# A change to a kernel

A Trainium2 kernel in raw Bass. Each change is traced through the code before it is run; then its result is given, and at the end why.

## The inputs

From the reference program:

~~~python
kernel_name = 'mk_conv_seq_d2_conv_nchw192_r2_f984e7'
~~~

The reference program's inputs, by name, type and shape:

~~~text
x: float32 [32, 96, 56, 56]
L0_conv_wg1: float32 [32, 96]
L0_conv_bn2_g: float32 [32]
L0_conv_bn2_b: float32 [32]
L0_conv_bn2_m: float32 [32]
L0_conv_bn2_v: float32 [32]
L0_conv_wg2: float32 [32, 32]
L0_conv_bg2: float32 [32]
L0_conv_beta: float32 [1]
L0_conv_w1d: float32 [96, 96, 3]
L0_conv_b1d: float32 [96]
L0_conv_bn1_g: float32 [96]
L0_conv_bn1_b: float32 [96]
L0_conv_bn1_m: float32 [96]
L0_conv_bn1_v: float32 [96]
L1_conv_w1: float32 [24, 96]
L1_conv_gamma: float32 [24]
L1_conv_beta: float32 [24]
L1_conv_running_mean: float32 [24]
L1_conv_running_var: float32 [24]
L1_conv_w2: float32 [864, 24]
L1_conv_b2: float32 [864]
L1_conv_bias: float32 [96]
~~~

## The kernel

This version passes the check below. Parts that the changes do not touch are left out, as marked.

~~~python
from contextlib import ExitStack
import concourse.bass as bass
from concourse import mybir
NIMG, C, H, W = 32, 96, 56, 56
HW = H * W
P = 128
QUAD = 32
PER = C // QUAD
GROUP = P // QUAD
NGROUP = NIMG // GROUP
TILES = NGROUP * PER
DCT = 7
BLK = H // DCT
CELLS = DCT * DCT
NF = 32
RED = 24
HID = 32
TAPS = 4
LEFT_UP, UP, RIGHT_UP, LEFT = 0, 1, 2, 3
EPS = 1e-05
ROUND = 12582912.0
PAD = W
BANK = 512
IN_BUFS = 9
OUT_BUFS = 4
FIRST_ROWS = (20, 18, 18, 0)
ROWS = (27, 18, 11, 0)
TAIL_ROWS = (24, 16, 9, 7)
LAST_ROWS = (22, 17, 10, 7)
AHEAD_FOLD = 6
BANK_A, BANK_B, BANK_D, BANK_S = 0, 2, 4, 7
D_FIRST = BANK // W
D_EDGE = BANK - D_FIRST * W
AHEAD = 5
QUARTER = HW // 4
GATE_HALF = QUARTER // 2
ARRAY_CELLS = ((0, 2), (0, 2), (0, 2))
FOLDED_1 = (4, 7)
ARRAY_AT = (BANK_D * BANK, (BANK_D + 1) * BANK, (BANK_D + 2) * BANK)
HEAD_PART = 5
ONCE = (4, 5)
E_GATE1 = 0
E_GATE2 = E_GATE1 + NF
E_CHAN = E_GATE2 + NF
E_GATE = E_CHAN + 5
E_HID = E_GATE + 6
E_END = E_HID + 4
N_ONES = 0
N_SHIFT = N_ONES + NF
N_TRI = N_SHIFT + 2 * NF
N_EDGE = N_TRI + NF
N_CHAN = N_EDGE + 2
N_BASIS = N_CHAN + C
N_TAP = N_BASIS + CELLS
N_END = N_TAP + TAPS * C
W_QUARTER = 0
W_IDENT = W_QUARTER + GROUP
W_BIAS = W_IDENT + P
W_MIX = W_BIAS + PER
W_HIDE = W_MIX + PER * C
W_IMAGE = W_HIDE + HID
W_PICK = W_IMAGE + GROUP
W_SPREAD = W_PICK + (2 * PER - 1) * QUAD
W_END = W_SPREAD + PER * P
S_MIXED = 0
S_TOTAL = S_MIXED + GROUP
S_HIDDEN = S_TOTAL + GROUP
S_TAPS = S_HIDDEN + GROUP
S_SPREAD = S_TAPS + TAPS * GROUP
S_MASK = S_SPREAD + PER * TAPS * GROUP
S_FILT = S_MASK + GROUP
S_GATE2 = S_FILT + PER * CELLS
S_SUM = S_GATE2 + 1
S_BOUNDS = S_SUM + 1
S_LATER = S_BOUNDS + 2
S_ABOVE = S_LATER + C
S_END = S_ABOVE + C
def tail(k):
    return k >= TILES - AHEAD_FOLD
def split(k):
    if k == 0:
        return FIRST_ROWS
    if not tail(k):
        return ROWS
    return TAIL_ROWS if k + 1 < TILES else LAST_ROWS
def top_b(k):
    return split(k)[0]
def top_a(k):
    return top_b(k) + split(k)[1]
def top_p(k):
    return top_a(k) + split(k)[2]
def chunks(rows):
    return [(0, (rows + 1) // 2), ((rows + 1) // 2, rows)]
def build(nc, x, early, narrow, wide, out):
    fp32 = mybir.dt.float32
    ALU = mybir.AluOpType
    ACT = mybir.ActivationFunctionType
    AX = mybir.AxisListType
# ... lines 99 to 101 left out
    with ExitStack() as ctx:
        def sb(name, shape):
            return ctx.enter_context(nc.sbuf_tensor(name, shape, fp32))
        def sem(name):
            return ctx.enter_context(nc.semaphore(name))
# ... lines 107 to 112 left out
        gate_in = sb("gate_in", [P, E_HID - E_GATE2])
        early_sb = sb("early_sb", [C, E_END - E_GATE2])
        narrow_sb = sb("narrow_sb", [NF, N_END])
        wide_sb = sb("wide_sb", [P, W_END])
        zeros = sb("zeros", [P, BANK])
        stats = sb("stats", [P, 2, PER, CELLS])
        sums = sb("sums", [P, 2 * PER])
        by_image = sb("by_image", [P, 2, PER, GROUP])
        lift = sb("lift", [C, GROUP])
        total = sb("total", [C, GROUP])
        hidden = sb("hidden", [HID, GROUP])
        taps = sb("taps", [C, TAPS, GROUP])
        spread = sb("spread", [P, PER * TAPS, GROUP])
        coef = sb("coef", [P, 2, PER, TAPS])
        diag = sb("diag", [P, 2, TAPS, P])
        edges = sb("edges", [P, 3, H])
        expo = sb("expo", [P, 1])
        rs_chan = sb("rs_chan", [C, 1])
        rs_gate = sb("rs_gate", [P, 1])
        rs_hid = sb("rs_hid", [HID, 1])
        a_chan = sb("a_chan", [C, 1])
        b_chan = sb("b_chan", [C, 1])
        a_gate = sb("a_gate", [P, 1])
        b_gate = sb("b_gate", [P, 1])
        a_hid = sb("a_hid", [HID, 1])
# ... lines 138 to 145 left out
        hit = sb("hit", [NF, C])
        chosen = sb("chosen", [NF, PER, QUAD])
        chosen_rows = sb("chosen_rows", [NF, PER, GROUP, QUAD])
        w_gate2 = gate_in[:, 0:NF]
        gate_par = gate_in[:, E_GATE - E_GATE2:E_HID - E_GATE2]
# ... lines 151 to 160 left out
        w_mix = wide_sb[:, W_MIX:W_HIDE].rearrange("p (t c) -> p t c", t=PER)
# ... lines 162 to 164 left out
        image_of = wide_sb[:, W_IMAGE:W_PICK]
# ... lines 166 to 168 left out
        banks = ctx.enter_context(nc.psum_tensor("banks", [P, 8, BANK], fp32))
        def two_banks(bank, rows):
            first = (rows + 1) // 2
            return banks[:, bank:bank + 2, :].rearrange("p b f -> p (b f)")[:, BANK - first * W:BANK + (rows - first) * W]
        def acc_a(k):
            return two_banks(BANK_A, top_p(k) - top_a(k))
        def acc_b(k):
            return two_banks(BANK_B, top_a(k) - top_b(k))
        def acc_d(k, first, end):
            return banks[:, BANK_D:BANK_S, :].rearrange("p b f -> p (b f)")[:, D_EDGE + first * W:D_EDGE + end * W]
        gate_out = banks[:, BANK_A:BANK_B, :].rearrange("p b f -> p (b f)")[:, BANK - GATE_HALF:BANK + GATE_HALF]
        def array_cells_of(j):
            first, end = ARRAY_CELLS[j]
            return banks[:, :, :].rearrange("p b f -> p (b f)")[:, ARRAY_AT[j]:ARRAY_AT[j] + (end - first) * W]
        small = banks[:, BANK_S, :]
        p_mixed = small[0:C, S_MIXED:S_TOTAL]
# ... lines 185 to 187 left out
        p_spread = small[:, S_SPREAD:S_MASK].rearrange("p (a n) -> p a n", n=GROUP)
# ... lines 189 to 195 left out
        def grid(k):
            return xin[:, k % IN_BUFS, :].rearrange("p (r c) -> p r c", c=W)
        def result(k):
            return xout[:, k % OUT_BUFS, :].rearrange("p (r c) -> p r c", c=W)
        def above_rows(k, first, end):
            return xin[:, k % IN_BUFS, first * W:end * W]
        def part_own(k):
            n = (H - top_p(k)) * (W - 1)
            flat = halves[:, k % 2, :, :].rearrange("p a f -> p (a f)")
            return [flat[:, i * n:(i + 1) * n].rearrange("p (r c) -> p r c", c=W - 1) for i in range(2)]
        def part_scaled_of(k):
            n = (H - top_p(k)) * (W - 1)
            flat = halves[:, k % 2, :, :].rearrange("p a f -> p (a f)")
            return flat[:, 2 * n:3 * n].rearrange("p (r c) -> p r c", c=W - 1)
        def weight(k, which):
            return coef[:, k // PER % 2, k % PER, which:which + 1]
        def window(first, end, which):
            rows = slice(first + 1, end + 1) if which == LEFT else slice(first, end)
            if which == RIGHT_UP:
                return rows, slice(1, W), slice(0, W - 1)
            return rows, slice(0, W - 1), slice(1, W)
# ... lines 217 to 220 left out
        wide_in = sem("wide_in")
# ... lines 222 to 245 left out
        later_mm = sem("later_mm")
        chosen_done = sem("chosen_done")
        rows_chosen = sem("rows_chosen")
        filt_mm = sem("filt_mm")
        mask_set = sem("mask_set")
        once_folded = sem("once_folded")
        twice_folded = sem("twice_folded")
        thrice_folded = sem("thrice_folded")
        cells_done = sem("cells_done")
        weighed = sem("weighed")
        summed = sem("summed")
        sums_done = sem("sums_done")
        total_mm = sem("total_mm")
        lift_done = sem("lift_done")
        total_done = sem("total_done")
        hidden_mm = sem("hidden_mm")
        hidden_done = sem("hidden_done")
        taps_mm = sem("taps_mm")
        gained_done = sem("gained_done")
        spread_mm = sem("spread_mm")
        spread_done = sem("spread_done")
        coef_done = sem("coef_done")
        diag_done = sem("diag_done")
        seeded_a = sem("seeded_a")
        seeded_b = sem("seeded_b")
        seeded_d = sem("seeded_d")
        conv_a = sem("conv_a")
        conv_b = sem("conv_b")
        a_out = sem("a_out")
        b_out = sem("b_out")
        tap0_done = sem("tap0_done")
        d_half = sem("d_half")
        part_seeded = sem("part_seeded")
# ... lines 279 to 284 left out
        edge_begun = sem("edge_begun")
        edge_out = sem("edge_out")
        block = ctx.enter_context(nc.Block())
        @block.sync
        def _(sp):
            sp.dma_start(gate_one[:, :], early.rearrange("(q j t) e -> q j (t e)", j=1, t=PER).broadcast_to(
                [QUAD, GROUP, PER * E_END])).then_inc(gate_one_in, 16)
            sp.dma_start(wide_sb[:, 0:W_BIAS], wide[:, 0:W_BIAS]).then_inc(ident_in, 16)
            for t in range(PER):
                sp.dma_start(image0[:, t, :], x_image0[t]).then_inc(image0_in[t], 16)
            def load(k, first=0, end=H):
                return sp.dma_start(xin[:, k % IN_BUFS, PAD + first * W:PAD + end * W],
                                    x_tiles[k // PER, k % PER][:, first * W:end * W])
            def store(k, first=0, end=H):
                sp.dma_start(out_tiles[k // PER, k % PER][:, first * W:end * W],
                             xout[:, k % OUT_BUFS, first * W:end * W]).then_inc(stored[k % OUT_BUFS], 16)
# ... lines 301 to 303 left out
            load(2, HEAD_PART * BLK, H).then_inc(loaded[2], 16)
            sp.dma_start(wide_sb[:, W_BIAS:W_END], wide[:, W_BIAS:W_END]).then_inc(wide_in, 16)
            for k in range(PER, IN_BUFS):
                load(k).then_inc(loaded[k], 16)
            for k in range(TILES - 1):
                sp.wait_ge(b_out, k + 1)
                sp.wait_ge(edge_out, k + 1)
                if k + IN_BUFS < TILES:
                    load(k + IN_BUFS).then_inc(loaded[k % IN_BUFS], 16)
# ... lines 313 to 321 left out
            sp.wait_ge(d_out, TILES)
            sp.wait_ge(edge_out, TILES)
            store(k, 0, top_b(k))
            sp.wait_ge(b_out, TILES)
            store(k, top_b(k), top_a(k))
            for b in range(OUT_BUFS):
# ... lines 328 to 330 left out
        def _(pool):
            eng = nc.gpsimd
            eng.memset(expo[:, :], -0.5).then_inc(expo_set, 1)
            pool.wait_ge(expo_set, 1)
            pool.wait_ge(fold, 3)
            eng.tensor_tensor(rs_gate[:, :], b_gate[:, :], expo[:, 0:1], ALU.pow).then_inc(rsqrt_done, 1)
            eng.tensor_tensor(rs_chan[:, :], b_chan[:, :], expo[0:C, :], ALU.pow).then_inc(rsqrt_done, 1)
            eng.tensor_tensor(rs_hid[:, :], b_hid[:, :], expo[0:HID, 0:1], ALU.pow).then_inc(rsqrt_done, 1)
            def fold_once(j, first=0, end=DCT):
                cells = xin[:, j % IN_BUFS, PAD:].rearrange("p (a h f) -> p a h f", a=DCT, h=2)[:, first:end, :, :]
                eng.tensor_tensor(halves[:, j % 2, first:end, :], cells[:, :, 0, :], cells[:, :, 1, :],
                                  ALU.add).then_inc(once_folded, 1)
            def fold_twice(j):
                cells = halves[:, j % 2, :, :].rearrange("p a (h f) -> p a h f", h=2)
                eng.tensor_tensor(cells[:, :, 0, :], cells[:, :, 0, :], cells[:, :, 1, :],
                                  ALU.add).then_inc(twice_folded, 1)
            def fold_thrice(j):
                cells = halves[:, j % 2, :, 0:2 * W].rearrange("p a (h f) -> p a h f", h=2)
                eng.tensor_tensor(rows8[:, j % 2, :].rearrange("p (a f) -> p a f", a=DCT), cells[:, :, 0, :],
                                  cells[:, :, 1, :], ALU.add).then_inc(thrice_folded, 1)
            pool.wait_ge(loaded[1], 16)
            fold_once(1, *FOLDED_1)
            for j in ONCE:
                pool.wait_ge(loaded[j], 16)
                pool.wait_ge(cells_done, 2)
                fold_once(j)
            def part_rows(k):
                n = k - (TILES - AHEAD_FOLD)
                top, rows = top_p(k), H - top_p(k)
                scaled = part_scaled_of(k)
                own = part_own(k)
                for product, which in enumerate((RIGHT_UP, LEFT)):
                    irows, cols, ocols = window(top, H, which)
                    each = weight(k, which).rearrange("p (r c) -> p r c", r=1).broadcast_to([P, rows, W - 1])
                    eng.tensor_tensor(own[product], grid(k)[:, irows, cols], each, ALU.mult).then_inc(part_product, 1)
                pool.wait_ge(part_seeded, n + 1)
                pool.wait_ge(part_product, 2 * n + 1)
                to = result(k)[:, top:H, 0:W - 1]
                eng.tensor_tensor(to, to, own[0], ALU.add).then_inc(part_step, 1)
                to = result(k)[:, top:H, 1:W]
                pool.wait_ge(part_product, 2 * n + 2)
                pool.wait_ge(part_step, 2 * n + 1)
                eng.tensor_tensor(to, to, own[1], ALU.add).then_inc(part_step, 1)
                pool.wait_ge(part_scaled, n + 1)
                pool.wait_ge(part_step, 2 * n + 2)
                eng.tensor_tensor(to, to, scaled, ALU.add).then_inc(part_out, 1)
            for k in range(TILES):
                pool.wait_ge(coef_done, k // PER + 1)
                pool.wait_ge(pad_zeroed, 1)
                if k >= OUT_BUFS:
                    pool.wait_ge(stored[k % OUT_BUFS], 16 * (k // OUT_BUFS))
                pool.wait_ge(loaded[k % IN_BUFS], 16 * (k // IN_BUFS + 1))
                n = top_a(k)
                rows = grid(k)[:, 0:n, 0:2]
                each = coef[:, k // PER % 2, k % PER, UP:RIGHT_UP + 1].rearrange("p (r c) -> p r c", r=1)
                eng.tensor_tensor(edges[:, 0:2, 0:n].rearrange("p c r -> p r c"), rows, each.broadcast_to([P, n, 2]),
                                  ALU.mult).then_inc(edge_begun, 1)
                pool.wait_ge(edge_begun, 2 * k + 1)
                eng.tensor_tensor(edges[:, 2, 0:n], edges[:, 0, 0:n], edges[:, 1, 0:n], ALU.add).then_inc(edge_begun, 1)
                pool.wait_ge(edge_begun, 2 * k + 2)
                eng.tensor_tensor(result(k)[:, 0:n, 0], edges[:, 2, 0:n],
                                  bias[:, k % PER:k % PER + 1].broadcast_to([P, n]), ALU.add).then_inc(edge_out, 1)
                if tail(k):
                    part_rows(k)
                j = k + AHEAD + 1
                if j < TILES:
                    pool.wait_ge(loaded[j % IN_BUFS], 16 * (j // IN_BUFS + 1))
                    pool.wait_ge(cells_done, j - 1)
                    fold_once(j)
                    pool.wait_ge(once_folded, j - ONCE[0] + 2)
                    fold_twice(j)
                    pool.wait_ge(twice_folded, j - AHEAD)
                    fold_thrice(j)
        @block.vector
        def _(dve):
# ... lines 406 to 410 left out
            for t in range(PER):
                vec.tensor_tensor(gate_w[:, t, :].rearrange("p (j o) -> p j o", j=GROUP),
                                  gate_one[:, E_END * t:E_END * t + NF].rearrange("p (j o) -> p j o", j=1).broadcast_to(
                                      [P, GROUP, NF]),
                                  quarter_of.rearrange("p (j o) -> p j o", o=1).broadcast_to([P, GROUP, NF]),
                                  ALU.mult).then_inc(gate_placed, 1)
            dve.wait_ge(early_in, 16)
            for j in range(GROUP):
                vec.tensor_copy(gate_in[QUAD * j:QUAD * (j + 1), :], early_sb[0:NF, 0:E_HID - E_GATE2]).then_inc(gate_copied, 1)
            vec.tensor_scalar(b_chan[:, :], chan_par[:, 4:5], EPS, None, ALU.add).then_inc(fold, 1)
            vec.tensor_scalar(b_hid[:, :], hid_par[:, 3:4], EPS, None, ALU.add).then_inc(fold, 1)
            dve.wait_ge(gate_copied, GROUP)
            vec.tensor_scalar(b_gate[:, :], gate_par[:, 3:4], EPS, None, ALU.add).then_inc(fold, 1)
            dve.wait_ge(rsqrt_done, 1)
            vec.tensor_tensor(a_gate[:, :], gate_par[:, 0:1], rs_gate[:, :], ALU.mult).then_inc(fold, 1)
            dve.wait_ge(fold, 4)
            vec.tensor_tensor(b_gate[:, :], gate_par[:, 2:3], a_gate[:, :], ALU.mult).then_inc(fold, 1)
            dve.wait_ge(fold, 5)
            vec.tensor_tensor(b_gate[:, :], gate_par[:, 1:2], b_gate[:, :], ALU.subtract).then_inc(folded, 1)
            dve.wait_ge(rsqrt_done, 3)
            vec.tensor_tensor(a_chan[:, :], chan_par[:, 2:3], rs_chan[:, :], ALU.mult).then_inc(fold, 1)
            vec.tensor_tensor(b_chan[:, :], chan_par[:, 0:1], chan_par[:, 1:2], ALU.subtract).then_inc(fold, 1)
            vec.tensor_tensor(a_hid[:, :], hid_par[:, 0:1], rs_hid[:, :], ALU.mult).then_inc(fold, 1)
            dve.wait_ge(fold, 8)
            vec.tensor_tensor(b_chan[:, :], b_chan[:, :], a_chan[:, :], ALU.mult).then_inc(fold, 1)
            vec.tensor_tensor(b_hid[:, :], hid_par[:, 2:3], a_hid[:, :], ALU.mult).then_inc(fold, 1)
            dve.wait_ge(fold, 10)
            vec.tensor_tensor(b_chan[:, :], b_chan[:, :], chan_par[:, 3:4], ALU.add).then_inc(folded, 1)
            vec.tensor_tensor(b_hid[:, :], hid_par[:, 1:2], b_hid[:, :], ALU.subtract).then_inc(folded, 1)
            vec.tensor_scalar(a_hid[:, :], a_hid[:, :], 1.0 / HW, None, ALU.mult).then_inc(folded, 1)
            def cells_of(j, first=0, end=DCT):
                return stats[:, 0, j % PER, first * DCT:end * DCT].rearrange("p (a c) -> p a c", c=DCT)
            def sum_direct(j, first=0, end=DCT):
                return vec.tensor_reduce(cells_of(j, first, end),
                                         xin[:, j % IN_BUFS, PAD + first * BLK * W:PAD + end * BLK * W].rearrange(
                                             "p (a b c d) -> p a c b d", b=BLK, c=DCT, d=BLK), AX.XY, ALU.add)
            def sum_array(j):
                first, end = ARRAY_CELLS[j]
                dve.wait_ge(array_cells, j + 1)
                return vec.tensor_reduce(stats[:, 0, j % PER, first * DCT:end * DCT],
                                         array_cells_of(j).rearrange("p (c d) -> p c d", d=BLK),
                                         AX.X, ALU.add)
            def sum_once_folded(j, folds, first=0, end=DCT):
                dve.wait_ge(once_folded, folds)
                return vec.tensor_reduce(cells_of(j, first, end), halves[:, j % 2, first:end, :].rearrange(
                    "p a (b c d) -> p a c b d", c=DCT, d=BLK), AX.XY, ALU.add)
            def sum_thrice_folded(j):
                dve.wait_ge(thrice_folded, j - AHEAD)
                return vec.tensor_reduce(stats[:, 0, j % PER, :], rows8[:, j % 2, :].rearrange(
                    "p (c d) -> p c d", d=BLK), AX.X, ALU.add)
            def sum_ahead(j):
                if j in ONCE:
                    sum_once_folded(j, j - ONCE[0] + 2).then_inc(cells_done, 1)
                else:
                    sum_thrice_folded(j).then_inc(cells_done, 1)
            def of_image(n):
                return p_mask.rearrange("p (a n) -> p a n", a=1).broadcast_to([P, n, GROUP])
            def weigh_cells(g):
                dve.wait_ge(cells_done, PER * (g + 1))
                vec.tensor_tensor(stats[:, 1, :, :].rearrange("p t c -> p (t c)"),
                                  stats[:, 0, :, :].rearrange("p t c -> p (t c)"), p_filt, ALU.mult).then_inc(weighed, 1)
                dve.wait_ge(weighed, g + 1)
                vec.tensor_reduce(sums[:, :], stats[:, :, :, :].rearrange("p k t c -> p (k t) c"), AX.X,
                                  ALU.add).then_inc(summed, 1)
                dve.wait_ge(summed, g + 1)
                vec.tensor_tensor(by_image[:, :, :, :].rearrange("p k t n -> p (k t) n"),
                                  sums[:, :].rearrange("p (a n) -> p a n", n=1).broadcast_to([P, 2 * PER, GROUP]),
                                  of_image(2 * PER), ALU.mult).then_inc(sums_done, 1)
            def total_step(g):
                dve.wait_ge(lift_done, g + 1)
                vec.scalar_tensor_tensor(out=total[:, :], in0=lift[:, :], scalar=1.0, in1=p_total,
                                         op0=ALU.add, op1=ALU.mult).then_inc(total_done, 1)
            def gained_step(g):
                dve.wait_ge(taps_mm, g + 1)
                vec.scalar_tensor_tensor(out=taps[:, :, :],
                                         in0=lift[:, :].rearrange("p (k n) -> p k n", k=1).broadcast_to([C, TAPS, GROUP]),
                                         scalar=1.0, in1=p_taps, op0=ALU.add, op1=ALU.mult).then_inc(gained_done, 1)
            def coef_steps(g):
                dve.wait_ge(spread_mm, g + 1)
                vec.tensor_tensor(spread[:, :, :], p_spread, image_of.rearrange("p (a n) -> p a n", a=1).broadcast_to(
                    [P, PER * TAPS, GROUP]), ALU.mult).then_inc(spread_done, 1)
                dve.wait_ge(spread_done, g + 1)
                if g > 1:
                    dve.wait_ge(edge_out, PER * (g - 1))
                vec.tensor_reduce(coef[:, g % 2, :, :].rearrange("p t k -> p (t k)"), spread[:, :, :],
                                  AX.X, ALU.add).then_inc(coef_done, 1)
            dve.wait_ge(gate_tanh, 1)
            vec.tensor_scalar(xg[:, :], gate_act[:, :], 0.0, gate_par[0:NF, 5:6], ALU.max, ALU.add).then_inc(xg_done, 1)
            dve.wait_ge(s_mm, 1)
            vec.reciprocal(inv_s[:, :], p_s).then_inc(assign, 1)
            dve.wait_ge(assign, 1)
            vec.tensor_scalar(share[:, :], xg[:, :], inv_s[:, 0:1], float(C), ALU.mult, ALU.mult).then_inc(assign, 1)
            dve.wait_ge(assign, 2)
            vec.tensor_scalar(count[:, :], share[:, :], ROUND, -ROUND, ALU.add, ALU.add).then_inc(counted, 1)
            dve.wait_ge(loaded[0], 16)
            sum_direct(0, 2, 3)
            dve.wait_ge(narrow_in, 16)
            dve.wait_ge(bounds_mm, 1)
            vec.tensor_tensor(bounds[:, :], p_bounds, edge, ALU.add).then_inc(assign, 1)
            dve.wait_ge(assign, 3)
            vec.tensor_scalar(p_above, chan, bounds[:, 0:1], None, ALU.is_ge).then_inc(assign, 1)
            dve.wait_ge(assign, 4)
            vec.scalar_tensor_tensor(out=hit[:, :], in0=chan, scalar=bounds[:, 1:2], in1=p_above,
                                     op0=ALU.is_lt, op1=ALU.mult).then_inc(hit_done, 1)
            sum_direct(0, 3, 5)
            dve.wait_ge(later_mm, 1)
            vec.scalar_tensor_tensor(out=chosen[:, :, :].rearrange("p t q -> p (t q)"), in0=p_later, scalar=0.5,
                                     in1=hit[:, :], op0=ALU.is_lt, op1=ALU.mult).then_inc(chosen_done, 1)
            sum_direct(0, 5, DCT)
            sum_array(0).then_inc(cells_done, 1)
# ... lines 521 to 526 left out
            dve.wait_ge(loaded[2], 16)
            sum_direct(2, HEAD_PART, DCT)
            sum_array(2).then_inc(cells_done, 1)
            dve.wait_ge(mask_set, 1)
            dve.wait_ge(filt_mm, 1)
            weigh_cells(0)
            dve.wait_ge(loaded[PER], 16)
            sum_direct(PER, 0, 3)
            total_step(0)
            sum_direct(PER, 3, 5)
            gained_step(0)
            sum_direct(PER, 5, DCT).then_inc(cells_done, 1)
            dve.wait_ge(wide_in, 16)
            coef_steps(0)
            dve.wait_ge(coef_done, 1)
            dve.wait_ge(pad_zeroed, 1)
            vec.tensor_scalar(acc_d(0, 0, top_b(0)), above_rows(0, 0, top_b(0)), weight(0, UP), bias[:, 0:1],
                              ALU.mult, ALU.add).then_inc(seeded_d, 1)
            def tap(k, which, first, end):
                irows, cols, ocols = window(first, end, which)
                if which == LEFT_UP:
                    dve.wait_ge(seeded_d, k + 1)
                elif which == RIGHT_UP:
                    dve.wait_ge(tap0_done, k + 1)
                else:
                    dve.wait_ge(tap2_done, k + 1)
                    if k >= OUT_BUFS:
                        dve.wait_ge(stored[k % OUT_BUFS], 16 * (k // OUT_BUFS))
                acc = acc_d(k, first, end).rearrange("p (r c) -> p r c", c=W)[:, :, ocols]
                to = result(k)[:, first:end, ocols] if which == LEFT else acc
                return vec.scalar_tensor_tensor(out=to, in0=grid(k)[:, irows, cols], scalar=weight(k, which),
                                                in1=acc, op0=ALU.mult, op1=ALU.add)
            def finish_mixed(k):
                irows, cols, ocols = window(top_b(k), top_a(k), LEFT)
                dve.wait_ge(conv_b, k + 1)
                if k >= OUT_BUFS:
                    dve.wait_ge(stored[k % OUT_BUFS], 16 * (k // OUT_BUFS))
                vec.scalar_tensor_tensor(out=result(k)[:, top_b(k):top_a(k), ocols], in0=grid(k)[:, irows, cols],
                                         scalar=weight(k, LEFT), in1=acc_b(k).rearrange("p (r c) -> p r c", c=W)[:, :, ocols],
                                         op0=ALU.mult, op1=ALU.add).then_inc(b_out, 1)
            for k in range(TILES):
                g, t = k // PER, k % PER
                ahead = g + 1 < NGROUP
                if k > 0:
                    finish_mixed(k - 1)
                tap(k, LEFT_UP, 0, top_b(k)).then_inc(tap0_done, 1)
                if k == 0:
                    sum_ahead(AHEAD - 1)
                if t == 1 and ahead:
                    total_step(g + 1)
                if t == 2 and ahead:
                    gained_step(g + 1)
                tap(k, RIGHT_UP, 0, top_b(k)).then_inc(tap2_done, 1)
                if t == 2 and ahead:
                    coef_steps(g + 1)
                if tail(k + 1):
                    tap(k, LEFT, 0, D_FIRST).then_inc(d_half, 1)
                    tap(k, LEFT, D_FIRST, top_b(k)).then_inc(d_out, 1)
                else:
                    tap(k, LEFT, 0, top_b(k)).then_inc(d_out, 1)
                if k + AHEAD < TILES:
                    sum_ahead(k + AHEAD)
                if t == 0 and ahead:
                    weigh_cells(g + 1)
            finish_mixed(TILES - 1)
        @block.scalar
        def _(act):
            sca = nc.scalar
            sca.dma_start(early_sb[:, :], early[:, E_GATE2:E_END]).then_inc(early_in, 16)
            sca.dma_start(narrow_sb[:, :], narrow).then_inc(narrow_in, 16)
            act.wait_ge(zeroed, 1)
            sca.activation(gate_act[:, :], zeros[0:NF, 0:1], ACT.Tanh)
            act.wait_ge(folded, 1)
            act.wait_ge(gate_mm, 1)
            sca.activation(gate_out, gate_out, ACT.Relu, bias=b_gate[:, :], scale=a_gate[:, :],
                           accum_out=gate_sum[:, :]).then_inc(gate_relu, 1)
            act.wait_ge(gate2_mm, 1)
            sca.activation(gate_act[:, :], p_gate2, ACT.Tanh, bias=gate_par[0:NF, 4:5],
                           scale=1.0 / HW).then_inc(gate_tanh, 1)
            act.wait_ge(chosen_done, 1)
            sca.activation(chosen_rows[:, :, :, :],
                           chosen[:, :, :].rearrange("p t (j q) -> p t j q", j=1).broadcast_to([NF, PER, GROUP, QUAD]),
                           ACT.Copy).then_inc(rows_chosen, 1)
            act.wait_ge(wide_in, 16)
            act.wait_ge(filt_mm, 1)
            sca.activation(p_mask, image_of, ACT.Copy).then_inc(mask_set, 1)
            def lift_relu(g):
                act.wait_ge(total_mm, g + 1)
                sca.activation(lift[:, :], p_mixed, ACT.Relu, bias=b_chan[:, :],
                               scale=a_chan[:, :]).then_inc(lift_done, 1)
            def hidden_relu(g):
                act.wait_ge(hidden_mm, g + 1)
                sca.activation(hidden[:, :], p_hidden, ACT.Relu, bias=b_hid[:, :],
                               scale=a_hid[:, :]).then_inc(hidden_done, 1)
            def diagonals(k):
                act.wait_ge(coef_done, k // PER + 1)
                for which in (LEFT_UP, RIGHT_UP, LEFT):
                    sca.activation(diag[:, k % 2, which, :], ident, ACT.Copy, scale=weight(k, which)).then_inc(diag_done, 1)
            def seed(k, acc, first, end):
                act.wait_ge(loaded[k % IN_BUFS], 16 * (k // IN_BUFS + 1))
                return sca.activation(acc, above_rows(k, first, end), ACT.Identity, bias=bias[:, k % PER:k % PER + 1],
                                      scale=weight(k, UP))
            def seed_a(k):
                if k > 0:
                    act.wait_ge(a_out, k)
                seed(k, acc_a(k), top_a(k), top_p(k)).then_inc(seeded_a, 1)
            def seed_b(k):
                if k == 0:
                    act.wait_ge(warmed, 1)
                else:
                    act.wait_ge(b_out, k)
                seed(k, acc_b(k), top_b(k), top_a(k)).then_inc(seeded_b, 1)
            def seed_d(k):
                if tail(k):
                    act.wait_ge(d_half, k - (TILES - AHEAD_FOLD) + 1)
                    seed(k, acc_d(k, 0, D_FIRST), 0, D_FIRST)
                    act.wait_ge(d_out, k)
                    seed(k, acc_d(k, D_FIRST, top_b(k)), D_FIRST, top_b(k)).then_inc(seeded_d, 1)
                    return
                act.wait_ge(d_out, k)
                seed(k, acc_d(k, 0, top_b(k)), 0, top_b(k)).then_inc(seeded_d, 1)
            def part(k):
                n = k - (TILES - AHEAD_FOLD)
                act.wait_ge(stored[k % OUT_BUFS], 16 * (k // OUT_BUFS))
                seed(k, xout[:, k % OUT_BUFS, top_p(k) * W:], top_p(k), H).then_inc(part_seeded, 1)
                act.wait_ge(thrice_folded, TILES - AHEAD_FOLD)
                if n >= 2:
                    act.wait_ge(part_out, n - 1)
                irows, cols, ocols = window(top_p(k), H, LEFT_UP)
                sca.activation(part_scaled_of(k), grid(k)[:, irows, cols], ACT.Copy,
                               scale=weight(k, LEFT_UP)).then_inc(part_scaled, 1)
            def finish_array(k):
                act.wait_ge(conv_a, k + 1)
                if k >= OUT_BUFS:
                    act.wait_ge(stored[k % OUT_BUFS], 16 * (k // OUT_BUFS))
                sca.activation(xout[:, k % OUT_BUFS, top_a(k) * W:top_p(k) * W], acc_a(k), ACT.Copy).then_inc(a_out, 1)
            act.wait_ge(folded, 4)
            lift_relu(0)
            hidden_relu(0)
            act.wait_ge(pad_zeroed, 1)
            act.wait_ge(coef_done, 1)
            seed_a(0)
            diagonals(0)
            for k in range(TILES):
                g, t = k // PER, k % PER
                seed_b(k)
                if tail(k):
                    part(k)
                if t == 1 and g + 1 < NGROUP:
                    lift_relu(g + 1)
                finish_array(k)
                if t == 1 and g + 1 < NGROUP:
                    hidden_relu(g + 1)
                if k + 1 < TILES:
                    diagonals(k + 1)
                    seed_a(k + 1)
                    seed_d(k + 1)
        @block.tensor
        def _(pe):
            mm = nc.tensor.matmul
            def warm(products, columns=GATE_HALF):
                for _ in range(products):
                    mm(banks[:, BANK_D, 0:columns], zeros[:, 0:P], zeros[:, 0:columns], start=True, stop=True)
            def sum_cells(j, begin, stop):
                first, end = ARRAY_CELLS[j]
                cells = xin[:, j % IN_BUFS, PAD:].rearrange("p (a b f) -> p a b f", a=DCT, b=BLK)
                for b in range(begin, stop):
                    ins = mm(array_cells_of(j), ident, cells[:, first:end, b, :],
                             start=(b == 0), stop=(b == BLK - 1))
                if stop == BLK:
                    ins.then_inc(array_cells, 1)
            pe.wait_ge(zeroed, 1)
            def prime(bank):
                for b in range(bank, bank + 2):
                    mm(banks[:, b, :], zeros[:, 0:P], zeros[:, :], start=True, stop=True)
            def keep_warm(products, columns=BANK):
                for _ in range(products):
                    ins = mm(banks[:, BANK_B + 1, 0:columns], zeros[:, 0:P], zeros[:, 0:columns], start=True, stop=True)
                return ins
            prime(BANK_B)
            warm(2)
            pe.wait_ge(gate_placed, PER)
            for t in range(PER):
                if t == PER - 1:
                    warm(2)
                pe.wait_ge(image0_in[t], 16)
                for half in range(2):
                    part = slice(GATE_HALF * half, GATE_HALF * (half + 1))
                    ins = mm(gate_out[:, part], gate_w[:, t, :], image0[:, t, part], start=(t == 0), stop=(t == PER - 1))
            ins.then_inc(gate_mm, 1)
            warm(3)
            pe.wait_ge(gate_relu, 1)
            mm(p_gate2, w_gate2, gate_sum[:, :], start=True, stop=True).then_inc(gate2_mm, 1)
            warm(1)
            pe.wait_ge(narrow_in, 16)
            pe.wait_ge(xg_done, 1)
            mm(p_s, ones, xg[:, :], start=True, stop=True).then_inc(s_mm, 1)
            warm(1)
            pe.wait_ge(counted, 1)
            for b in range(2):
                ins = mm(p_bounds[:, b:b + 1], shift[:, b, :], count[:, :], start=True, stop=True)
            ins.then_inc(bounds_mm, 1)
            pe.wait_ge(loaded[0], 16)
            sum_cells(0, 0, 3)
            pe.wait_ge(hit_done, 1)
            mm(p_later, tri, hit[:, :], start=True, stop=True).then_inc(later_mm, 1)
            sum_cells(0, 3, BLK)
            pe.wait_ge(rows_chosen, 1)
            for t in range(PER):
                ins = mm(p_filt[:, CELLS * t:CELLS * (t + 1)],
                         chosen_rows[:, t, :, :].rearrange("p j q -> p (j q)"), basis,
                         start=True, stop=True)
            ins.then_inc(filt_mm, 1)
            def mix(g):
                pe.wait_ge(sums_done, g + 1)
                for t in range(PER):
                    mm(p_mixed, w_mix[:, t, :], by_image[:, 1, t, :], start=(t == 0), stop=(t == PER - 1))
                for t in range(PER):
                    ins = mm(p_total, pick[t], by_image[:, 0, t, :], start=(t == 0), stop=(t == PER - 1))
                ins.then_inc(total_mm, 1)
            def hide(g):
                pe.wait_ge(total_done, g + 1)
                mm(p_hidden, w_hid, total[:, :], start=True, stop=True).then_inc(hidden_mm, 1)
            def make_taps(g):
                pe.wait_ge(hidden_done, g + 1)
                for which in range(TAPS):
                    ins = mm(p_taps[:, which, :], w_tap[:, which, :], hidden[:, :], start=True, stop=True)
                ins.then_inc(taps_mm, 1)
            def spread_taps(g):
                pe.wait_ge(gained_done, g + 1)
                for t in range(PER):
                    ins = mm(p_spread[:, TAPS * t:TAPS * (t + 1), :], to_rows[:, t, :], taps[:, :, :],
                             start=True, stop=True)
                ins.then_inc(spread_mm, 1)
            def add_tap(k, acc, top, first, end, which):
                irows, cols, ocols = window(top + first, top + end, which)
                to = acc.rearrange("p (r c) -> p r c", c=W)[:, first:end, ocols]
                return mm(to, diag[:, k % 2, which, :], grid(k)[:, irows, cols],
                          start=False, stop=(which == LEFT), skip_group_check=True)
            def array_taps(k, chunk):
                for n, which in enumerate((LEFT_UP, RIGHT_UP, LEFT)):
                    if k == 0 and chunk == 0:
                        pe.wait_ge(diag_done, n + 1)
                    ins = add_tap(k, acc_a(k), top_a(k), *chunks(top_p(k) - top_a(k))[chunk], which)
                return ins
            def mixed_taps(k, chunk):
                for which in (LEFT_UP, RIGHT_UP):
                    ins = add_tap(k, acc_b(k), top_b(k), *chunks(top_a(k) - top_b(k))[chunk], which)
                return ins
            pe.wait_ge(loaded[1], 16)
            sum_cells(1, 0, BLK)
            pe.wait_ge(part_in, 16)
            sum_cells(2, 0, BLK)
            prime(BANK_A)
            keep_warm(1)
            pe.wait_ge(wide_in, 16)
            mix(0)
            keep_warm(1)
            hide(0)
            keep_warm(1, BANK // 2)
            make_taps(0)
            keep_warm(1, BANK // 4)
            spread_taps(0)
            keep_warm(2).then_inc(warmed, 1)
            for k in range(TILES):
                g, t = k // PER, k % PER
                ahead = g + 1 < NGROUP
                if k > 0:
                    pe.wait_ge(diag_done, 3 * k + 3)
                pe.wait_ge(seeded_a, k + 1)
                array_taps(k, 0)
                if t == 1 and ahead:
                    mix(g + 1)
                array_taps(k, 1).then_inc(conv_a, 1)
                pe.wait_ge(seeded_b, k + 1)
                if t == 2 and ahead:
                    spread_taps(g + 1)
                mixed_taps(k, 0)
                if t == 1 and ahead:
                    hide(g + 1)
                mixed_taps(k, 1).then_inc(conv_b, 1)
                if t == 1 and ahead:
                    make_taps(g + 1)
def constants():
    import numpy as np
    low_x = [0, 0, 1, 1, 0, 2, 2, 1, 2, 0, 3, 4, 0, 1, 3, 0, 1, 2, 3, 4, 5, 0, 1, 2, 3, 4, 5, 6, 1, 2, 3, 4]
    low_y = [0, 1, 0, 1, 2, 0, 1, 2, 2, 3, 0, 0, 4, 3, 1, 5, 4, 3, 2, 1, 0, 6, 5, 4, 3, 2, 1, 0, 6, 5, 4, 3]
    def wave(freq):
        f = np.array(freq, np.float64)[:, None]
        r = np.cos(np.pi * f * (np.arange(DCT)[None, :] + 0.5) / DCT) / np.sqrt(DCT)
        return np.where(f == 0, r, r * np.sqrt(2.0))
# ... lines 818 to 828 left out
    rows = np.arange(P)
# ... lines 830 to 841 left out
def kernel(x, L0_conv_wg1, L0_conv_bn2_g, L0_conv_bn2_b, L0_conv_bn2_m, L0_conv_bn2_v, L0_conv_wg2,
# ... lines 843 to 867 left out
    wide[:, W_BIAS:W_MIX] = np.tile(a(L1_conv_bias).reshape(QUAD, PER), (GROUP, 1))
    wide[:, W_MIX:W_HIDE] = np.tile(mix, (GROUP, 1))
# ... lines 870 to 873 left out
    args = [nc.dram_tensor(name, v.shape, mybir.dt.float32, kind="ExternalInput").ap() for name, v in arrays.items()]
    out = nc.dram_tensor("out", (NIMG, C, H, W), mybir.dt.float32, kind="ExternalOutput").ap()
# ... lines 876 to 879 left out
~~~

## The check

Each version is built for the chip and then run in the instruction-level simulator with its race detector on. The run must end, and the outputs must be finite and agree with the reference within bounds. A version can fail by a data race, a semaphore race, a deadlock, NaN or inf, wrong values, a read of memory that it has not written, or a refusal by the build. The simulator fills memory that was never written with NaN and refuses most reads of bytes that still belong to an earlier tile.

## Change 1, to the kernel above

~~~diff
--- before.py
+++ after.py
@@ -17,6 +17,7 @@
 HID = 32
 TAPS = 4
 LEFT_UP, UP, RIGHT_UP, LEFT = 0, 1, 2, 3
+ORDER = (LEFT_UP, RIGHT_UP, LEFT)
 EPS = 1e-05
 ROUND = 12582912.0
 PAD = W
@@ -122,7 +123,6 @@
         total = sb("total", [C, GROUP])
         hidden = sb("hidden", [HID, GROUP])
         taps = sb("taps", [C, TAPS, GROUP])
-        spread = sb("spread", [P, PER * TAPS, GROUP])
         coef = sb("coef", [P, 2, PER, TAPS])
         diag = sb("diag", [P, 2, TAPS, P])
         edges = sb("edges", [P, 3, H])
@@ -255,6 +255,7 @@
         weighed = sem("weighed")
         summed = sem("summed")
         sums_done = sem("sums_done")
+        mixed_mm = sem("mixed_mm")
         total_mm = sem("total_mm")
         lift_done = sem("lift_done")
         total_done = sem("total_done")
@@ -263,7 +264,6 @@
         taps_mm = sem("taps_mm")
         gained_done = sem("gained_done")
         spread_mm = sem("spread_mm")
-        spread_done = sem("spread_done")
         coef_done = sem("coef_done")
         diag_done = sem("diag_done")
         seeded_a = sem("seeded_a")
@@ -375,7 +375,7 @@
                 pool.wait_ge(part_step, 2 * n + 2)
                 eng.tensor_tensor(to, to, scaled, ALU.add).then_inc(part_out, 1)
             for k in range(TILES):
-                pool.wait_ge(coef_done, k // PER + 1)
+                pool.wait_ge(coef_done, GROUP * (k // PER + 1))
                 pool.wait_ge(pad_zeroed, 1)
                 if k >= OUT_BUFS:
                     pool.wait_ge(stored[k % OUT_BUFS], 16 * (k // OUT_BUFS))
@@ -478,6 +478,7 @@
                                   of_image(2 * PER), ALU.mult).then_inc(sums_done, 1)
             def total_step(g):
                 dve.wait_ge(lift_done, g + 1)
+                dve.wait_ge(total_mm, g + 1)
                 vec.scalar_tensor_tensor(out=total[:, :], in0=lift[:, :], scalar=1.0, in1=p_total,
                                          op0=ALU.add, op1=ALU.mult).then_inc(total_done, 1)
             def gained_step(g):
@@ -485,15 +486,6 @@
                 vec.scalar_tensor_tensor(out=taps[:, :, :],
                                          in0=lift[:, :].rearrange("p (k n) -> p k n", k=1).broadcast_to([C, TAPS, GROUP]),
                                          scalar=1.0, in1=p_taps, op0=ALU.add, op1=ALU.mult).then_inc(gained_done, 1)
-            def coef_steps(g):
-                dve.wait_ge(spread_mm, g + 1)
-                vec.tensor_tensor(spread[:, :, :], p_spread, image_of.rearrange("p (a n) -> p a n", a=1).broadcast_to(
-                    [P, PER * TAPS, GROUP]), ALU.mult).then_inc(spread_done, 1)
-                dve.wait_ge(spread_done, g + 1)
-                if g > 1:
-                    dve.wait_ge(edge_out, PER * (g - 1))
-                vec.tensor_reduce(coef[:, g % 2, :, :].rearrange("p t k -> p (t k)"), spread[:, :, :],
-                                  AX.X, ALU.add).then_inc(coef_done, 1)
             dve.wait_ge(gate_tanh, 1)
             vec.tensor_scalar(xg[:, :], gate_act[:, :], 0.0, gate_par[0:NF, 5:6], ALU.max, ALU.add).then_inc(xg_done, 1)
             dve.wait_ge(s_mm, 1)
@@ -536,9 +528,7 @@
             sum_direct(PER, 3, 5)
             gained_step(0)
             sum_direct(PER, 5, DCT).then_inc(cells_done, 1)
-            dve.wait_ge(wide_in, 16)
-            coef_steps(0)
-            dve.wait_ge(coef_done, 1)
+            dve.wait_ge(coef_done, GROUP)
             dve.wait_ge(pad_zeroed, 1)
             vec.tensor_scalar(acc_d(0, 0, top_b(0)), above_rows(0, 0, top_b(0)), weight(0, UP), bias[:, 0:1],
                               ALU.mult, ALU.add).then_inc(seeded_d, 1)
@@ -577,8 +567,6 @@
                 if t == 2 and ahead:
                     gained_step(g + 1)
                 tap(k, RIGHT_UP, 0, top_b(k)).then_inc(tap2_done, 1)
-                if t == 2 and ahead:
-                    coef_steps(g + 1)
                 if tail(k + 1):
                     tap(k, LEFT, 0, D_FIRST).then_inc(d_half, 1)
                     tap(k, LEFT, D_FIRST, top_b(k)).then_inc(d_out, 1)
@@ -611,15 +599,24 @@
             act.wait_ge(filt_mm, 1)
             sca.activation(p_mask, image_of, ACT.Copy).then_inc(mask_set, 1)
             def lift_relu(g):
-                act.wait_ge(total_mm, g + 1)
+                act.wait_ge(mixed_mm, g + 1)
                 sca.activation(lift[:, :], p_mixed, ACT.Relu, bias=b_chan[:, :],
                                scale=a_chan[:, :]).then_inc(lift_done, 1)
             def hidden_relu(g):
                 act.wait_ge(hidden_mm, g + 1)
                 sca.activation(hidden[:, :], p_hidden, ACT.Relu, bias=b_hid[:, :],
                                scale=a_hid[:, :]).then_inc(hidden_done, 1)
+            def pick_coef(g):
+                act.wait_ge(spread_mm, g + 1)
+                if g > 1:
+                    act.wait_ge(edge_out, PER * (g - 1))
+                    act.wait_ge(b_out, PER * (g - 1))
+                for j in range(GROUP):
+                    rows = slice(QUAD * j, QUAD * (j + 1))
+                    sca.activation(coef[rows, g % 2, :, :].rearrange("p t k -> p (t k)"), p_spread[rows, :, j],
+                                   ACT.Copy).then_inc(coef_done, 1)
             def diagonals(k):
-                act.wait_ge(coef_done, k // PER + 1)
+                act.wait_ge(coef_done, GROUP * (k // PER + 1))
                 for which in (LEFT_UP, RIGHT_UP, LEFT):
                     sca.activation(diag[:, k % 2, which, :], ident, ACT.Copy, scale=weight(k, which)).then_inc(diag_done, 1)
             def seed(k, acc, first, end):
@@ -663,8 +660,9 @@
             act.wait_ge(folded, 4)
             lift_relu(0)
             hidden_relu(0)
+            pick_coef(0)
             act.wait_ge(pad_zeroed, 1)
-            act.wait_ge(coef_done, 1)
+            act.wait_ge(coef_done, GROUP)
             seed_a(0)
             diagonals(0)
             for k in range(TILES):
@@ -675,6 +673,8 @@
                 if t == 1 and g + 1 < NGROUP:
                     lift_relu(g + 1)
                 finish_array(k)
+                if t == 2 and g + 1 < NGROUP:
+                    pick_coef(g + 1)
                 if t == 1 and g + 1 < NGROUP:
                     hidden_relu(g + 1)
                 if k + 1 < TILES:
@@ -740,7 +740,8 @@
             def mix(g):
                 pe.wait_ge(sums_done, g + 1)
                 for t in range(PER):
-                    mm(p_mixed, w_mix[:, t, :], by_image[:, 1, t, :], start=(t == 0), stop=(t == PER - 1))
+                    ins = mm(p_mixed, w_mix[:, t, :], by_image[:, 1, t, :], start=(t == 0), stop=(t == PER - 1))
+                ins.then_inc(mixed_mm, 1)
                 for t in range(PER):
                     ins = mm(p_total, pick[t], by_image[:, 0, t, :], start=(t == 0), stop=(t == PER - 1))
                 ins.then_inc(total_mm, 1)
@@ -763,10 +764,10 @@
                 to = acc.rearrange("p (r c) -> p r c", c=W)[:, first:end, ocols]
                 return mm(to, diag[:, k % 2, which, :], grid(k)[:, irows, cols],
                           start=False, stop=(which == LEFT), skip_group_check=True)
-            def array_taps(k, chunk):
-                for n, which in enumerate((LEFT_UP, RIGHT_UP, LEFT)):
+            def array_taps(k, chunk, taps_of):
+                for which in taps_of:
                     if k == 0 and chunk == 0:
-                        pe.wait_ge(diag_done, n + 1)
+                        pe.wait_ge(diag_done, ORDER.index(which) + 1)
                     ins = add_tap(k, acc_a(k), top_a(k), *chunks(top_p(k) - top_a(k))[chunk], which)
                 return ins
             def mixed_taps(k, chunk):
@@ -794,10 +795,11 @@
                 if k > 0:
                     pe.wait_ge(diag_done, 3 * k + 3)
                 pe.wait_ge(seeded_a, k + 1)
-                array_taps(k, 0)
+                array_taps(k, 0, ORDER)
+                array_taps(k, 1, ORDER[:1])
                 if t == 1 and ahead:
                     mix(g + 1)
-                array_taps(k, 1).then_inc(conv_a, 1)
+                array_taps(k, 1, ORDER[1:]).then_inc(conv_a, 1)
                 pe.wait_ge(seeded_b, k + 1)
                 if t == 2 and ahead:
                     spread_taps(g + 1)
~~~

### Trace

**Step 1. The hunks in order.**
- `ORDER` is added, the tuple (0, 2, 3).
- The SBUF buffer `spread` is removed.
- The semaphore `mixed_mm` is added and `spread_done` is removed.
- The Pool wait on `coef_done` is scaled by GROUP = 4.
- `total_step` gains a wait on `total_mm`.
- `coef_steps` leaves VectorE with its waits on `spread_mm`, `spread_done` and `edge_out`.
- The head of VectorE drops `wide_in` and waits `coef_done` >= 4.
- The t == 2 call to `coef_steps` is removed.
- `lift_relu` now waits on `mixed_mm`. `pick_coef` is new on ScalarE, with four copies from `p_spread` (bank 7) into `coef`. The `diagonals` wait is scaled.
- ScalarE calls `pick_coef(0)` in the head and `pick_coef(g + 1)` at t == 2.
- `mix` puts `mixed_mm` on its third `p_mixed` matmul.
- `array_taps` takes a tap list, and chunk 1 is split around `mix`.

**Step 2. Names.** NGROUP = 32/4 = 8, TILES = 24, and tail tiles start at 18. No printed line uses `spread` or `spread_done` any longer. `image_of` is still read by the `p_mask` copy. `ORDER.index(which) + 1` gives 1, 2, 3, the same values as the old `n + 1`.

**Step 3. Are the `pick_coef` operands legal and the values right?** Each source `p_spread[rows, :, j]` is [32, 12] in PSUM with step 4, and the destination is [32, 12] fp32 in SBUF. Start partitions are 0, 32, 64 and 96, and ScalarE reads PSUM. `spread_taps` writes index `TAPS * t + which`, which matches the order "p (t k)". The old product with `image_of` summed over n picked the image of each row. The values in `image_of` are left out. The printed layout (`chosen_rows` as "(j q)") puts image j on rows 32j to 32j+31, so column j is the one kept. All 128 rows are written by three matmuls before `spread_mm`.

**Step 4. `coef_done` counts.** Group g ends at 4(g+1). Tile 0 needs 4, tile 3 needs 8 and tile 23 needs 32. Pool and `diagonals` both use `GROUP * (k // PER + 1)`. VectorE reads `weight(k, …)` for k > 0 without its own wait. It waits `seeded_d` >= k + 1, and ScalarE sets that after `diagonals(k)`, which waited for the full count. The order is therefore carried across.

**Step 5. Is a `coef` slot overwritten while still read?** `pick_coef(2)` runs at k = 5 and reuses slot 0 of group 0 (tiles 0 to 2). It waits `edge_out` >= 3 and `b_out` >= 3. `b_out` of tile 2 comes from `finish_mixed(2)`, after all of tile 2's VectorE taps. Pool's `part_rows` reads only the coefficients of groups 6 and 7, and no group 8 overwrites them. At k = 23, `ahead` is false. The slot is free when it is written.

**Step 6. The dropped `wide_in` wait.** VectorE next reads `bias` and weights. It waits `coef_done` >= 4, raised by ScalarE after `act.wait_ge(wide_in, 16)`. That order holds.

**Step 7. Can the moved work deadlock?** At k = 2 ScalarE runs `seed_b(2)`, `finish_array(2)` and then `pick_coef(1)`, which needs `spread_mm` >= 2. TensorE has given `conv_a` and passed `seeded_b` >= 3, and it needs `gained_done` >= 2. VectorE's `gained_step(1)` follows the LEFT_UP tap of tile 2, which needs `seeded_d` >= 3, given at the end of ScalarE's trip k = 1. It also needs `taps_mm` >= 2, from TensorE's trip k = 1. No cycle exists. At k = 5 the extra `b_out` >= 3 is already covered by `seed_b(5)`, which waited for 5. In the head, `pick_coef(0)` needs `gained_step(0)`, and that needs only `lift` and `taps_mm`.

**Step 8. The split of chunk 1.** At t == 1 LEFT_UP of chunk 1 is accumulated in bank 1, then `mix` writes bank 7, then RIGHT_UP and LEFT are accumulated. The `start=True` in `mix` clears bits in bank 7 only. The trn2 zero region is one bank times the written quadrants, as the Trainium skill's PSUM page states. The sums of bank 1 survive, and `conv_a` still rides on the last matmul.

**Step 9. `lift` and `total` data.** `lift_relu(g+1)` overwrites `lift` after `mixed_mm`, which follows `sums_done`. VectorE produced that after `gained_step(g)`. `total_step` reads `p_total` after the new `total_mm` wait. By bytes, these accesses are ordered.

**Step 10. Who touches bank 7 between `mixed_mm` and `total_mm`?** In `mix(0)`, TensorE runs three matmuls into `p_mixed`, `small[0:C, 0:4]`. The third does `ins.then_inc(mixed_mm, 1)`. TensorE then proceeds with no wait to three matmuls into `p_total`. By `S_TOTAL` and `S_HIDDEN` that is columns 4 to 7 of `small`, bank 7, with output rows for C = 96 channels, so quadrants 0 to 2. ScalarE sits at `act.wait_ge(mixed_mm, g + 1)` and at value 1 reads `p_mixed`: bank 7, partitions 0 to 95. Does anything hold one back? ScalarE waits only for `mixed_mm`, and the `p_total` matmuls wait for nothing from ScalarE. `lift_done` is awaited by VectorE alone.

The columns differ, but the Trainium skill's PSUM page says that a TensorE write and a ScalarE read in one bank and quadrant collide even at disjoint columns. It says the hardware neither arbitrates nor stalls, and that the guard must be by bank and quadrant. Before the change `act.wait_ge(total_mm, g + 1)` put the read after all six matmuls. The same pair recurs at k = 1, 4, …, 19 for groups 1 to 7. This one does not close.

**Step 11. Remaining users of bank 7.** `hide` waits `total_done`, which follows both `lift_done` and `total_mm`, so it is clear of both reads. `make_taps` waits `hidden_done` and `spread_taps` waits `gained_done`. After `spread_mm(g)`, `pick_coef` reads bank 7 while TensorE works in banks 2 and 3. VectorE's next read there, `weigh_cells` at t == 0, is behind `seeded_d`, which follows `pick_coef` on ScalarE. TensorE's next `mix` is behind `sums_done`. Only the pair of step 10 is open.

**Step 12. Weighing.** The coefficient move, the counts and the tap split are all ordered. The open pair is `lift_relu` reading `p_mixed` while the `p_total` matmuls of the same `mix` write bank 7 in the same quadrants. It first arises at group 0, directly behind the increment, and no semaphore lies between. The data values would otherwise be right, so the expected first failure is a PSUM bank conflict reported as a race. The remaining doubt is whether the detector judges this pair by bank rather than by bytes.

Verdict before the run: it fails with a data race (chance of passing: 14 in 100).

### Result

The version failed with a data race.

~~~text
PsumBankConflict: PSUM bank conflict (core 0): Activation READ(banks) and the earlier PE WRITE(banks) both use PSUM bank 7, partitions 0-31, and nothing orders them: the earlier instruction is PE instruction #58 and engine Activation is only synchronized with PE instructions through #55.
Prior Instruction I-1701 :  PE Matmult out=[dt.float32@banks_set+3588:[[4096, 96], [1, 4]]] in=[dt.float32@by_image_set+8:[[24, 128], [1, 4]], dt.float32@wide_sb_set+459:[[1003, 128], [1, 96]]] start_tensor_calc=False stop_tensor_calc=True tile_size=(128, 128) tile_position=(0, 0)  update:S[total_mm]++1
Current Instruction I-1113 : ACT Activation wait:S[mixed_mm]>=1 out=[dt.float32@lift_set:[[4, 96], [1, 4]]] in=[dt.float32@banks_set+3584:[[4096, 96], [1, 4]], dt.float32@b_chan_set:[[1, 96], [1, 1]], dt.float32@a_chan_set:[[1, 96], [1, 1]], 0] func=ActivationFunctionType.Relu  update:S[lift_done]++1
~~~

## Trying a fix

Step 10 found this pair: PE #58, the last p_total matmul, writes bank 7 while Activation, ordered only through PE #55, reads p_mixed for lift_relu(0). TensorE needs a lift_done wait before p_total; returning lift_relu to total_mm would discard its early start.

~~~diff
--- before.py
+++ after.py
@@ -743,4 +743,5 @@
                     ins = mm(p_mixed, w_mix[:, t, :], by_image[:, 1, t, :], start=(t == 0), stop=(t == PER - 1))
                 ins.then_inc(mixed_mm, 1)
+                pe.wait_ge(lift_done, g + 1)
                 for t in range(PER):
                     ins = mm(p_total, pick[t], by_image[:, 0, t, :], start=(t == 0), stop=(t == PER - 1))
~~~

Each p_total matmul now follows the completed p_mixed read, in all eight groups. The new risk is a deadlock through ScalarE. At t == 1, lift_relu stands before finish_array, and the waits ahead of it need only conv_b of the previous tile, folds and stores, nothing behind this mix. VectorE still gets lift_done and then total_mm. Later bank 7 users keep their waits, so a hidden second fault is the main doubt. Chance of passing: 91 in 100.

The patched version passed the check.

The pass confirms that the added wait closes the reported pair and brings no deadlock; the patched version was not run on a chip. It cures the fault. It gives up the overlap of `lift_relu` with `p_total` and with the later RIGHT_UP and LEFT taps of chunk 1, since TensorE stands still meanwhile. The forecast's "need only conv_b of the previous tile, folds and stores" is false: `seed` also waits for `loaded`. No other printed place needs mending.

## Why change 1 failed

The deciding rule is on the Trainium skill's PSUM page: two engines must be kept apart by bank and quadrant, not by address. Before the change, `act.wait_ge(total_mm, g + 1)` put the read behind all six matmuls of `mix`.

If the accesses overlap on a chip, that page says that this pairing raises `PSUM_COLLISION`, and that colliding readers mostly get wrong data. The harm on a chip is not run here.

The trace in hindsight. The forecast of a data race was right, and step 10 decided it. Its recurrence at k = 1, 4, …, 19 recounts correctly, but the failing run stopped at group 0, so those trips were not shown failing. Step 12 left open whether the checker judges by bank or by bytes; the message settles that it judges by bank. Step 3 rested on the left-out values of `image_of`. The patched version keeps `pick_coef`, the scaled `coef_done` waits and the split of `array_taps`, and its pass agrees with steps 3 to 8. The trace named no second fault, and the patched run showed none.

To carry over. When a semaphore increment is moved to an earlier matmul so that a reader on ScalarE or VectorE can start sooner, list the matmuls issued after it and check that none writes the bank and quadrant being read, even at other columns, unless it is ordered after that read.
